# A change to a kernel

A Trainium2 kernel in raw Bass. Each change is traced through the code before it is run; then its result is given, and at the end why.

## The inputs

The reference program's inputs, by name, type and shape:

~~~text
L0_attn_x: float32 [8, 512, 128]
L0_attn_w_qkv: float32 [128, 3072]
L0_attn_w_out: float32 [1024, 128]
L0_attn_b_out: float32 [128]
L0_ffn_norm_gamma: float32 [128]
L0_ffn_slot_norm_gamma: float32 [128]
L0_ffn_slot_embeds: float32 [8, 64, 128]
L0_ffn_w1: float32 [8, 128, 512]
L0_ffn_b1: float32 [8, 512]
L0_ffn_w2: float32 [8, 512, 128]
L0_ffn_b2: float32 [8, 128]
L1_attn_w_kv_down: float32 [128, 128]
L1_attn_w_kv_up: float32 [128, 2048]
L1_attn_w_q: float32 [128, 1024]
L1_attn_w_out: float32 [1024, 128]
L1_ffn_gate_w: float32 [128, 8]
L1_ffn_w1: float32 [8, 128, 512]
L1_ffn_b1: float32 [8, 512]
L1_ffn_w2: float32 [8, 512, 128]
L1_ffn_b2: float32 [8, 128]
~~~

## The kernel

This version passes the check below. Parts that the changes do not touch are left out, as marked.

~~~python
from contextlib import ExitStack
import numpy as np
import concourse.bass as bass
from concourse import mybir
P = 128
B, T, D = 8, 512, 128
TT = T // P
NT = B * TT
H, DH = 16, 64
E_SLOT, S_SLOT = 8, 64
SLOTS = E_SLOT * S_SLOT
E_MOE, TOPK = 8, 2
# ... lines 13 to 22 left out
PAIRS = H // 2
N_PAIRS = B * PAIRS
HALF = B // 2
CAUSAL = TT * (TT + 1) // 2 * P
PROB_AT = {3: 0, 2: 512, 0: 896, 1: 1024}
SHIFTS = ((0, 3), (1, 3), (0, 2), (0, 0), (1, 2), (1, 0), (0, 1), (1, 1))
TURNS = (((0, 0),), ((0, 1), (0, 3)), ((1, 0),), ((1, 1), (1, 3)), ((0, 2), (1, 2)))
PT_AT = {(0, 0): 0, (0, 1): 512, (0, 3): 896, (1, 0): 1024, (1, 1): 1536, (1, 3): 1920, (0, 2): 2048, (1, 2): 2304}
# ... lines 31 to 33 left out
class Core:
    def __init__(self, nc, ctx):
        self.nc, self.ctx, self.in_use = nc, ctx, []
        self.x = self.sb("x_tokens", [P, NT, D])
        self.ident = self.sb("ident", [P, P])
        self.tile_stats = self.sb("tile_stats", [P, NT, 6])
        self.early = self.sb("early", [P, 2, 2, HID])
        self.pair_hi = self.sb("pair_hi", [P, B, T], F32R)
        self.pair_lo = self.sb("pair_lo", [P, B, T], F32R)
# ... lines 43 to 47 left out
        self.bank = [ctx.enter_context(nc.psum_tensor(f"bank{i}", [P, 512], F32)) for i in range(8)]
    def sb(self, name, shape, dt=F32, ctx=None):
        return (ctx or self.ctx).enter_context(self.nc.sbuf_tensor(name, shape, dt))
    def sem(self, name):
        self.in_use.append(self.nc.alloc_semaphore(name=name))
        return self.in_use[-1]
    def end_phase(self):
        self.nc.clear_and_free_semaphores(self.in_use)
        self.nc.all_engine_barrier()
        self.in_use = []
# ... lines 58 to 60 left out
class Links:
    def __init__(self, engine, semaphore):
        self.engine, self.semaphore, self.count = engine, semaphore, 0
    def __call__(self, ins):
        self.count += 1
        ins.then_inc(self.semaphore, 1)
        self.engine.wait_ge(self.semaphore, self.count)
def norm_chain(core, dve, link, st, tiles, s_var, s_root, turn, rms=False):
    nc, bn = core.nc, core.tile_stats[:, tiles]
    mean, var, ve, a, rstd, root = (st[k][:, tiles] for k in ("mean", "var", "ve", "a", "rstd", "root"))
# ... lines 71 to 85 left out
def norm_root(core, act, st, tiles, s_var, s_root, turn):
    act.wait_ge(s_var, turn)
    core.nc.scalar.activation(st["root"][:, tiles], st["ve"][:, tiles], ACT.Sqrt).then_inc(s_root, 1)
ALL = slice(0, NT)
def stats_buffers(core, ctx, pre):
    st = {k: core.sb(f"{pre}_{k}", [P, NT], ctx=ctx) for k in ("mean", "var", "ve", "a", "rstd", "root")}
    return st
class Attention:
    def __init__(self, core, ctx, pre, w, alibi, qk):
        def sb(name, shape, dt=F32):
# ... lines 96 to 194 stand in the diff
    turn0, turn1 = bank[6:8]
    slopes = [float(s) for s in alibi_slopes()]
    turn_to = (turn0, turn1, turn0, ys[0], turn1)
    def score_at(u, i):
        return {3: xs[u][:, 0:512], 2: ys[u][:, 0:384], 0: ys[u][:, 384:512], 1: zs[u][:, 0:256]}[i]
    with ExitStack() as ctx:
        def sb(name, shape, dt=F32):
            return core.sb(f"{pre}_{name}", shape, dt, ctx)
        def sem(name):
            return core.sem(f"{pre}a_{name}")
        wo = sb("wo", [P, PAIRS, D])
        rel = sb("rel", [P, T])
        xt_seq = sb("xt_seq", [P, 2, T], F32R)
# ... lines 208 to 216 left out
        s_xt = [sem(f"xt{j}_in") for j in range(TT)]
        s_q, s_k, s_qh, s_kh = sem("q_ready"), sem("k_ready"), sem("q_hi"), sem("k_hi")
        s_ql, s_kl = sem("q_lo"), sem("k_lo")
        s_v, s_vc = sem("v_ready"), sem("v_copied")
        s_s, s_sh, s_e = sem("scores"), sem("shifted"), sem("exps")
        s_inv, s_n = sem("inv_ready"), sem("normed")
        s_t, s_td, s_ta = sem("turned"), sem("turns_by_vector"), sem("turns_by_scalar")
# ... lines 224 to 238 stand in the diff
            slot(0, 0, "SVP")
            slot(0, 1, "STVP")
# ... lines 241 to 247 left out
        def seq(b, k):
            return b + k // PAIRS
        with nc.Block() as block:
            @block.sync
            def _(sp):
                def tokens(b, j):
# ... lines 254 to 263 stand in the diff
                with sp.Fori(1, B) as b:
                    for j in range(TT):
                        sp.wait_ge(s_v, PAIRS * b - 3 + j)
# ... lines 267 to 287 stand in the diff
                    to, done = (xs[0], s_q) if i == 0 else (xs[1], s_k)
                    if past(n):
                        pe.wait_ge(s_sh, 8 * (n - 1) + 1 + i)
                    hi, lo = (w_split[:, i, h, P * p:P * p + P] for h in range(2))
# ... lines 292 to 294 left out
                    pe.matmul(to[:], lo, xh, start=False, stop=True).then_inc(done, 1)
                def values(b, k):
                    n = PAIRS * b + k
                    half, j = (k + 2) // 4 % 2, (k + 2) % 4
                    if past(n + 1):
                        pe.wait_ge(s_sh, 8 * n + 8)
# ... lines 301 to 312 stand in the diff
                    pe.wait_ge(s_kl, n + 1)
                    for i in (0, 3, 2, 1):
                        for u in range(2):
# ... lines 316 to 321 left out
                            if i == 1 and u == 1:
                                pe.wait_ge(s_vc, min(n + 2, N_PAIRS) if isinstance(n, int) else n + 2)
# ... lines 324 to 336 left out
                def turn(b, k, c):
# ... lines 338 to 340 left out
                    if c == 0 and past(n):
# ... lines 342 to 349 stand in the diff
                        if not isinstance(n, int) or n + 1 < N_PAIRS:
# ... lines 351 to 361 left out
                def sum_values(b, k):
# ... lines 363 to 370 left out
                    for j in range(TT):
                        for u in range(2):
                            at = PT_AT[u, j]
# ... lines 374 to 388 left out
                def slot(b, k, work):
# ... lines 390 to 408 left out
                    if "A" in work:
# ... lines 410 to 418 stand in the diff
                def exponential(b, k, o):
                    n, ring = PAIRS * b + k, k % 2
# ... lines 421 to 425 left out
                def turn_copy(b, k, c):
                    act.wait_ge(s_t, 5 * (PAIRS * b + k) + c + 1)
                    nc.scalar.copy(pt[:, k % 2, 512 * c:512 * c + 512], turn_to[c][:]).then_inc(s_ta, 1)
                def q_high(b, k):
                    act.wait_ge(s_q, PAIRS * b + k + 1)
                    nc.scalar.copy(q_pair[:, k % 2, 0], xs[0][:]).then_inc(s_qh, 1)
                def k_high(b, k):
                    act.wait_ge(s_k, PAIRS * b + k + 1)
                    nc.scalar.copy(k_pair[:, k % 2, 0], xs[1][:]).then_inc(s_kh, 1)
                def v_copy(b, k):
                    act.wait_ge(s_v, PAIRS * b + k + 3)
                    nc.scalar.copy(v[:, (k + 2) // 4 % 2, (k + 2) % 4], zs[1][:]).then_inc(s_vc, 1)
                def av_copy(b, k):
                    act.wait_ge(s_a, PAIRS * b + k + 1)
# ... lines 440 to 448 stand in the diff
                    if "S" in work:
                        exponential(b, k, 0)
                    if "T" in work:
# ... lines 452 to 469 left out
                    if "T" in work:
# ... lines 471 to 479 stand in the diff
                def shift(b, k, o):
                    n, ring = PAIRS * b + k, k % 2
                    u, i = SHIFTS[o]
                    at, size = PROB_AT[i], P * (i + 1)
                    dve.wait_ge(s_s, 6 * n + (1, 2, 3, 3, 4, 4, 5, 6)[o])
                    dve.sem_inc(s_go, 1)
# ... lines 486 to 512 left out
                def add_output(b, k):
                    n, at = PAIRS * b + k, seq(b, k)
# ... lines 515 to 518 left out
                    nc.vector.tensor_tensor(rows, rows, ys[1][:], ALU.add).then_inc(s_x, 1)
                    if k % PAIRS == PAIRS - 1:
                        dve.wait_ge(s_x, n + 1)
                        for t in range(TT):
# ... lines 523 to 546 stand in the diff
                        q_low(b, k + 1)
                    if "T" in work:
# ... lines 549 to 552 left out
                        k_low(b, k + 1)
# ... lines 554 to 562 stand in the diff
    link(nc.vector.tensor_tensor(a, y, y, ALU.mult))
    link(nc.vector.tensor_tensor(a, a, v, ALU.mult))
    link(nc.vector.tensor_scalar(a, a, -0.5, 1.5, ALU.mult, ALU.add))
# ... lines 566 to 568 left out
def soft_moe(core, pre, w, spare, att=None):
    nc, x = core.nc, core.x
    with ExitStack() as ctx:
        def sb(name, shape, dt=F32):
            return core.sb(f"{pre}_{name}", shape, dt, ctx)
# ... lines 574 to 583 left out
        else:
            combine_and_prepare(core, pre, combine_t, expert_out, half_inv, att)
        core.end_phase()
def load_expert(sp, core, w, e, u, done):
# ... lines 588 to 596 stand in the diff
    turned, ring, turn_ring, sums = bank[0], bank[1:5], bank[5:7], bank[7]
    with ExitStack() as ctx:
        def sb(name, shape, dt=F32):
            return core.sb(f"{pre}_{name}", shape, dt, ctx)
        def sem(name):
            return core.sem(f"{pre}d_{name}")
        st = stats_buffers(core, ctx, pre + "_st")
# ... lines 604 to 614 left out
        s_stat, s_chain, s_var, s_root = sem("stats"), sem("chain"), sem("var"), sem("root")
# ... lines 616 to 621 left out
        s_seen = sem("z_seen")
# ... lines 623 to 634 left out
            def _(sp):
                for e in range(2):
                    load_expert(sp, core, w, e, e, s_early)
                sp.wait_ge(s_early, 16 * 4)
# ... lines 639 to 661 left out
                        ins = nc.vector.tensor_scalar(z[:, s, t], x[:, k], st["mean"][:, k, None], st["rstd"][:, k, None],
                                                      ALU.subtract, ALU.mult)
# ... lines 664 to 831 left out
    nc, bank = core.nc, core.bank
# ... lines 833 to 835 left out
        def sb(name, shape, dt=F32):
            return core.sb(f"{pre}_{name}", shape, dt, ctx)
        def sem(name):
            return core.sem(f"{pre}e_{name}")
# ... lines 840 to 846 left out
        s_seen = sem("w1_seen")
# ... lines 848 to 850 left out
        def steps(step, loop):
            step(0, 0, "F")
            step(1, 1, "FS")
            with loop(1, E_SLOT // 2) as i:
                step(2 * i, 0, "FS")
                step(2 * i + 1, 1, "FS")
            step(E_SLOT, 0, "S")
        with nc.Block() as block:
            @block.sync
            def _(sp):
                with sp.Fori(1, E_SLOT // 2) as i:
                    for u in range(2):
                        sp.wait_ge(s_w1l, 2 * i + u - 1)
                        sp.wait_ge(s_w2l, 2 * i + u - 1)
                        load_expert(sp, core, w, 2 * i + u, u, s_w[u])
# ... lines 866 to 904 left out
                def step(e, u, work):
                    if "F" in work:
                        first_layer(e, u)
                    if "S" in work:
                        second_layer(e - 1, 1 - u)
# ... lines 910 to 952 left out
    nc, x, ident, bank = core.nc, core.x, core.ident, core.bank
    turned, out = bank[0:3], bank[3:6]
    ST = SLOTS // P
    with ExitStack() as ctx:
        def sb(name, shape, dt=F32):
            return core.sb(f"{pre}_{name}", shape, dt, ctx)
        def sem(name):
            return core.sem(f"{pre}c_{name}")
        out_rows = sb("out_rows", [P, 3, ST, D])
        s_t, s_tc, s_mix, s_x = sem("outs_turned"), sem("outs_copied"), sem("mixed"), sem("x_added")
        s_stat = sem("stats")
# ... lines 964 to 988 left out
            def _(act):
                for b in range(B):
                    act.wait_ge(s_t, b + 1)
                    if b >= 3:
                        act.wait_ge(s_mix, b - 2)
                    nc.scalar.copy(out_rows[:, b % 3].rearrange("p k d -> p (k d)"), turned[b % 3][:]).then_inc(s_tc, 1)
            @block.vector
            def _(dve):
                def stats(b):
                    dve.wait_ge(s_x, TT * (b + 1))
                    for k in range(TT * b, TT * (b + 1)):
                        nc.vector.bn_stats(core.tile_stats[:, k], x[:, k]).then_inc(s_stat, 1)
# ... lines 1001 to 1010 left out
def combine_and_prepare(core, pre, combine_t, expert_out, half_inv, att):
    nc, x, ident, bank = core.nc, core.x, core.ident, core.bank
    turned, out, xt_bank = bank[0:3], bank[3:6], bank[6:8]
    xt_hi, xt_lo, w_split = core.pair_hi, core.pair_lo, att.w_split
    ST = SLOTS // P
    with ExitStack() as ctx:
        def sb(name, shape, dt=F32):
            return core.sb(f"{pre}_{name}", shape, dt, ctx)
        def sem(name):
            return core.sem(f"{pre}c_{name}")
        out_rows = sb("out_rows", [P, 3, ST, D])
        wq, wk = (core.early[:, i].rearrange("p a c -> p (a c)") for i in range(2))
        wv = sb("wv", [P, H * DH])
        q_scale = sb("q_scale", [P, H])
        bout = sb("bout", [P, D])
        st = stats_buffers(core, ctx, pre + "_first")
        xn = sb("xn", [P, HALF, TT, D])
        first_tiles = slice(0, TT * HALF)
        s_t, s_tc, s_mix, s_x = sem("outs_turned"), sem("outs_copied"), sem("mixed"), sem("x_added")
        s_q_in, s_k_in, s_v_in = sem("wq_in"), sem("wk_in"), sem("wv_in")
        s_bout_in = sem("bout_in")
        s_seen, s_qs, s_wh, s_wl = sem("weights_seen"), sem("q_scaled"), sem("weights_hi"), sem("weights_lo")
        s_stat, s_chain, s_var, s_root = sem("stats"), sem("chain"), sem("var"), sem("root")
        s_xn, s_turned, s_xh, s_xl = sem("xn_ready"), sem("x_turned"), sem("xt_hi"), sem("xt_lo")
        s_bias = sem("bias_added")
        with nc.Block() as block:
            @block.sync
            def _(sp):
                sp.dma_start(q_scale[:], att.w["q_scale"]).then_inc(s_q_in, 16)
                sp.dma_start(wq, att.qk[0]).then_inc(s_q_in, 16)
                sp.dma_start(wk, att.qk[1]).then_inc(s_k_in, 16)
                sp.dma_start(wv[:], att.w["qkv"][:, 2 * H * DH:3 * H * DH]).then_inc(s_v_in, 16)
                sp.dma_start(bout[:], att.w["b_out"].rearrange("(o d) -> o d", o=1)
                             .broadcast_to([P, D])).then_inc(s_bout_in, 16)
# ... lines 1045 to 1062 left out
            def _(pe):
# ... lines 1064 to 1070 left out
                def turn_tokens(b):
                    pe.wait_ge(s_xn, b + 1)
                    if b >= 2:
                        pe.wait_ge(s_xl, b - 1)
                    for t in range(TT):
                        ins = pe.transpose(xt_bank[b % 2][:, P * t:P * t + P], xn[:, b, t], ident[:])
                    ins.then_inc(s_turned, 1)
                turn(0)
                turn(1)
                for b in range(B):
# ... lines 1081 to 1085 left out
                    for t in range(TT):
                        cols = slice(P * t, P * t + P)
                        for k in range(ST):
# ... lines 1089 to 1099 stand in the diff
                    act.wait_ge(s_t, b + 1)
                    if b >= 3:
                        act.wait_ge(s_mix, b - 2)
                    nc.scalar.copy(out_rows[:, b % 3].rearrange("p k d -> p (k d)"), turned[b % 3][:]).then_inc(s_tc, 1)
                def weights_high(at, part, arrived, count):
                    act.wait_ge(arrived, count)
                    nc.scalar.copy(w_split[:, at, 0], part).then_inc(s_wh, 1)
                def xt_high(b):
                    act.wait_ge(s_turned, b + 1)
                    nc.scalar.copy(xt_hi[:, b], xt_bank[b % 2][:]).then_inc(s_xh, 1)
# ... lines 1110 to 1122 left out
            def _(dve):
                def add(b):
# ... lines 1125 to 1130 left out
                def stats(b):
                    dve.wait_ge(s_x, TT * (b + 1))
                    for k in range(TT * b, TT * (b + 1)):
                        nc.vector.bn_stats(core.tile_stats[:, k], x[:, k]).then_inc(s_stat, 1)
                def normed(b):
                    for k in range(TT * b, TT * (b + 1)):
                        ins = nc.vector.tensor_scalar(xn[:, b, k % TT], x[:, k], st["mean"][:, k:k + 1],
                                                      st["rstd"][:, k:k + 1], ALU.subtract, ALU.mult)
                    ins.then_inc(s_xn, 1)
                def xt_low(b):
# ... lines 1141 to 1168 stand in the diff
            return core.sb(f"{pre}_{name}", shape, dt, ctx)
        xt_hi, xt_lo = core.pair_hi, core.pair_lo
# ... lines 1171 to 1181 stand in the diff
        def sb(name, shape, dt=F32):
            return core.sb(f"{pre}_{name}", shape, dt, ctx)
        def sem(name):
            return core.sem(f"{pre}r_{name}")
        st = stats_buffers(core, ctx, pre + "_st")
        xn = sb("xn", [P, U, TT, D])
# ... lines 1188 to 1202 left out
        s_in = sem("inputs_in")
        s_stat, s_chain, s_var, s_root = sem("stats"), sem("chain"), sem("var"), sem("root")
        s_xn, s_t, s_ones = sem("xn_ready"), sem("turned"), sem("ones")
# ... lines 1206 to 1220 stand in the diff
                link = Links(dve, s_chain)
                norm_chain(core, dve, link, st, ALL, s_var, s_root, 1)
                def normed(b):
                    if b >= U:
                        dve.wait_ge(s_t, b - U + 1)
                    for k in range(TT * b, TT * (b + 1)):
                        ins = nc.vector.tensor_scalar(xn[:, b % U, k % TT], x[:, k], st["mean"][:, k:k + 1],
                                                      st["rstd"][:, k:k + 1], ALU.subtract, ALU.mult)
                    ins.then_inc(s_xn, 1)
# ... lines 1230 to 1256 left out
                dve.sem_inc(s_dg, 1)
                dve.wait_ge(s_mix, 1)
                link(nc.vector.tensor_copy(mix[:], bank[6][:, 0:TOPK * B]))
# ... lines 1260 to 1265 stand in the diff
                    if b >= U:
                        act.wait_ge(s_sum, b - U + 1)
                    nc.scalar.activation(xt_full[:, b % U], bank[b % U][:], ACT.Copy,
                                         accum_out=sums[:, b:b + 1]).then_inc(s_sum, 1)
# ... lines 1270 to 1277 stand in the diff
                        pe.wait_ge(s_lo, b - U + 1)
                    for t in range(TT):
# ... lines 1280 to 1282 left out
                pe.wait_ge(s_in, 48)
                pe.matmul(bank[5][0:B, 0:E_MOE], sums[:], gate[:], start=True, stop=True).then_inc(s_lg, 1)
# ... lines 1285 to 1295 stand in the diff
        def sb(name, shape, dt=F32):
            return core.sb(f"{pre}_{name}", shape, dt, ctx)
        def sem(name):
            return core.sem(f"{pre}x_{name}")
# ... lines 1300 to 1308 left out
        y_t = sb("y_t", [P, 2, T])
        s_w = [[sem(f"seq{s}_expert{k}_in") for k in range(TOPK)] for s in range(2)]
# ... lines 1311 to 1317 stand in the diff
        def loaded(b, s):
            return 16 * (b - s) + 32
        def steps(first, step, last, loop):
            first()
            with loop(0, B // 2 - 1) as i:
                step(2 * i + 1, 1)
                step(2 * i + 2, 0)
            step(B - 1, 1)
            last()
        with nc.Block() as block:
            @block.sync
            def _(sp):
# ... lines 1330 to 1336 left out
                def load_biases(experts, s):
                    for k, e in enumerate(experts):
                        sp.dma_start(bias[:, s, k], biases[:, e]).then_inc(s_bias[s], 16)
                for b in range(2):
# ... lines 1341 to 1348 stand in the diff
                        experts = experts_of(b)
                        sp.wait_ge(s_w1l, TOPK * (b - 1))
                        sp.wait_ge(s_w2l, TOPK * (b - 1))
# ... lines 1352 to 1359 stand in the diff
                        sp.dma_start(out[:, bass.ts(b, TT)], x[:, bass.ts(b, TT)]).then_inc(s_out, 16)
                    sp.wait_ge(s_out, 16 * B)
            @block.gpsimd
            def _(pool):
                def split_w1(b, s, k):
# ... lines 1365 to 1368 left out
                    pool.sem_inc(s_seen, 1)
                    nc.gpsimd.tensor_copy(w1_hi[:, k], w1[:, s, k]).then_inc(s_w1h, 1)
                    pool.wait_ge(s_w1h, j + 1)
                    nc.gpsimd.tensor_tensor(w1_lo[:, k], w1[:, s, k], w1_hi[:, k].bitcast(F32),
                                            ALU.subtract).then_inc(s_w1l, 1)
# ... lines 1374 to 1380 stand in the diff
                    j = TOPK * b + k
# ... lines 1382 to 1411 left out
                def first():
                    first_layer(0, 0)
                    first_layer(0, 1)
                    second_layer(0, 0, 0)
                def step(b, s):
                    first_layer(b, 0)
                    second_layer(b - 1, 1 - s, 1)
                    first_layer(b, 1)
                    turn_back(b - 1, 1 - s)
                    second_layer(b, s, 0)
# ... lines 1422 to 1448 left out
                def first():
                    gelus(0, 0, 0)
                    gelus(0, 0, 1)
                def step(b, s):
                    gelus(b, s, 0)
                    copy_out(b - 1, 1 - s)
                    gelus(b, s, 1)
# ... lines 1456 to 1496 left out
                def first():
                    split_w2(0, 0, 0)
                    remainders(0, 0)
                    split_w2(0, 0, 1)
                    mix_b2(0, 0)
                    remainders(0, 1)
# ... lines 1503 to 1511 left out
def load_stream(core, tokens, identity, w):
    PARTS = 4
    part = NT // PARTS
    ST = SLOTS // P
    nc, ident, bank = core.nc, core.ident, core.bank
    gammas, emb_hi, emb_lo, b1_t, b2_t = core.gammas, core.emb_hi, core.emb_lo, core.b1_t, core.b2_t
    with ExitStack() as ctx:
        def sb(name, shape, dt=F32):
            return core.sb(f"l_{name}", shape, dt, ctx)
# ... lines 1521 to 1528 left out
        s_emb_in, s_ident, s_in, s_stat = core.sem("embeds_in"), core.sem("identity_in"), core.sem("inputs_in"), core.sem("x_stats")
        s_chain, s_norm2, s_norm = core.sem("chain"), core.sem("norm2"), core.sem("norm")
# ... lines 1531 to 1583 left out
            def _(act):
                act.wait_ge(s_norm2, 1)
                nc.scalar.activation(norm[:], norm2[:], ACT.Sqrt).then_inc(s_norm, 1)
                act.wait_ge(s_bt, 1)
                nc.scalar.copy(b1_t[:], bank[1][:, 0:E_SLOT * HB]).then_inc(s_btc, 1)
                nc.scalar.copy(b2_t[:], bank[1][:, P:P + E_SLOT]).then_inc(s_btc, 1)
# ... lines 1590 to 1600 left out
def build(nc, a, out):
    with ExitStack() as ctx:
        core = Core(nc, ctx)
# ... lines 1604 to 1607 left out
        top = {k: a["L1_ffn_" + k] for k in ("gate_w", "w1", "b1", "w2", "b2")}
        qk = (a["L0_attn_w_qkv"][:, 0:H * DH], a["L0_attn_w_qkv"][:, H * DH:2 * H * DH])
        with ExitStack() as inner:
            att = Attention(core, inner, "a1", {"qkv": a["L0_attn_w_qkv"], "out": a["L0_attn_w_out"],
                                                "b_out": a["L0_attn_b_out"], "rel": a["distance"],
                                                "q_scale": a["q_scale"]}, True, qk)
            soft_moe(core, "s1", soft, att.w_split, att)
            attention(core, att)
# ... lines 1616 to 1626 stand in the diff
    return {
# ... lines 1628 to 1646 left out
~~~

## The check

Each version is built for the chip and then run in the instruction-level simulator with its race detector on. The run must end, and the outputs must be finite and agree with the reference within bounds. A version can fail by a data race, a semaphore race, a deadlock, NaN or inf, wrong values, a read of memory that it has not written, or a refusal by the build. The simulator fills memory that was never written with NaN and refuses most reads of bytes that still belong to an earlier tile.

## Change 1, to the kernel above

~~~diff
--- before.py
+++ after.py
@@ -96,99 +96,14 @@
             return core.sb(f"{pre}_{name}", shape, dt, ctx)
         self.pre, self.w, self.alibi, self.qk = pre, w, alibi, qk
         self.w_split = sb("w_split", [P, 3, 2, H * DH], F32R)
+        if not alibi:
+            self.kv = sb("kv", [P, 2, H * DH])
 def attention(core, att):
-    xt_hi, xt_lo = core.pair_hi, core.pair_lo
-    if not att.alibi:
-        prepare(core, att.pre, att.w, xt_hi, xt_lo, att.w_split)
-        core.end_phase()
-    attend(core, att, xt_hi, xt_lo, rest=range(HALF, B) if att.alibi else ())
+    attend(core, att, core.pair_hi, core.pair_lo, range(HALF if att.alibi else 0, B))
     core.end_phase()
-def prepare(core, pre, w, xt_hi, xt_lo, w_split):
-    nc, x, ident, bank = core.nc, core.x, core.ident, core.bank
-    with ExitStack() as ctx:
-        def sb(name, shape, dt=F32):
-            return core.sb(f"{pre}_{name}", shape, dt, ctx)
-        def sem(name):
-            return core.sem(f"{pre}p_{name}")
-        st = stats_buffers(core, ctx, pre + "_st")
-        xn = sb("xn", [P, 4, TT, D])
-        wq, wk = (core.early[:, i].rearrange("p a c -> p (a c)") for i in range(2))
-        wv = sb("wv", [P, H * DH])
-        wkd = sb("wkd", [P, P])
-        wkd_t = sb("wkd_t", [P, P])
-        s_in = sem("first_in")
-        s_stat, s_chain, s_var, s_root = sem("stats"), sem("chain"), sem("var"), sem("root")
-        s_xn, s_turned, s_xh, s_xl = sem("xn_ready"), sem("turned"), sem("xt_hi"), sem("xt_lo")
-        s_wh, s_wl = sem("weights_hi"), sem("weights_lo")
-        s_kd, s_kdt, s_kv = sem("kd_turned"), sem("kd_copied"), sem("kv_multiplied")
-        parts = ((0, wq, slice(0, 1024)),) + tuple(
-            (1 + c // 2, bank[c][:], slice(512 * (c % 2), 512 * (c % 2) + 512)) for c in range(4))
-        with nc.Block() as block:
-            @block.sync
-            def _(sp):
-                sp.dma_start(wkd[:], w["kv_down"]).then_inc(s_in, 16)
-                sp.dma_start(wv[:], w["kv_up"][:, H * DH:2 * H * DH]).then_inc(s_in, 16)
-            @block.vector
-            def _(dve):
-                norm_chain(core, dve, Links(dve, s_chain), st, ALL, s_var, s_root, 1)
-                def normed(b):
-                    if b >= 4:
-                        dve.wait_ge(s_turned, b - 3)
-                    for k in range(TT * b, TT * (b + 1)):
-                        ins = nc.vector.tensor_scalar(xn[:, b % 4, k % TT], x[:, k], st["mean"][:, k:k + 1],
-                                                      st["rstd"][:, k:k + 1], ALU.subtract, ALU.mult)
-                    ins.then_inc(s_xn, 1)
-                normed(0)
-                normed(1)
-                for b in range(B):
-                    if b + 2 < B:
-                        normed(b + 2)
-                    dve.wait_ge(s_xh, b + 1)
-                    nc.vector.tensor_tensor(xt_lo[:, b], bank[4 + b % 4][:], xt_hi[:, b].bitcast(F32),
-                                            ALU.subtract).then_inc(s_xl, 1)
-                    if b < len(parts):
-                        at, part, cols = parts[b]
-                        dve.wait_ge(s_wh, b + 1)
-                        if at == 0:
-                            nc.vector.scalar_tensor_tensor(out=w_split[:, 0, 1, cols], in0=part, scalar=DH ** -0.5,
-                                                           in1=w_split[:, 0, 0, cols].bitcast(F32), op0=ALU.mult,
-                                                           op1=ALU.subtract).then_inc(s_wl, 1)
-                        else:
-                            nc.vector.tensor_tensor(w_split[:, at, 1, cols], part, w_split[:, at, 0, cols].bitcast(F32),
-                                                    ALU.subtract).then_inc(s_wl, 1)
-            @block.scalar
-            def _(act):
-                act.wait_ge(s_kd, 1)
-                nc.scalar.copy(wkd_t[:], bank[7][:, 0:P]).then_inc(s_kdt, 1)
-                norm_root(core, act, st, ALL, s_var, s_root, 1)
-                for i, (at, part, cols) in enumerate(parts):
-                    if at == 0:
-                        nc.scalar.mul(w_split[:, 0, 0, cols], part, DH ** -0.5).then_inc(s_wh, 1)
-                    else:
-                        act.wait_ge(s_kv, i)
-                        nc.scalar.copy(w_split[:, at, 0, cols], part).then_inc(s_wh, 1)
-                for b in range(B):
-                    act.wait_ge(s_turned, b + 1)
-                    nc.scalar.copy(xt_hi[:, b], bank[4 + b % 4][:]).then_inc(s_xh, 1)
-            @block.tensor
-            def _(pe):
-                pe.wait_ge(s_in, 32)
-                pe.transpose(bank[7][:, 0:P], wkd[:], ident[:]).then_inc(s_kd, 1)
-                pe.wait_ge(s_kdt, 1)
-                for c in range(4):
-                    up = (wk, wv[:])[c // 2]
-                    pe.matmul(bank[c][:], wkd_t[:], up[:, 512 * (c % 2):512 * (c % 2) + 512], start=True,
-                              stop=True).then_inc(s_kv, 1)
-                for b in range(B):
-                    pe.wait_ge(s_xn, b + 1)
-                    if b >= 4:
-                        pe.wait_ge(s_xl, b - 3)
-                    for t in range(TT):
-                        ins = pe.transpose(bank[4 + b % 4][:, P * t:P * t + P], xn[:, b % 4, t], ident[:])
-                    ins.then_inc(s_turned, 1)
 def past(value):
     return not isinstance(value, int) or value > 0
-def attend(core, att, xt_hi, xt_lo, rest=()):
+def attend(core, att, xt_hi, xt_lo, rest):
     nc, x, ident, bank = core.nc, core.x, core.ident, core.bank
     pre, alibi, w_split = att.pre, att.alibi, att.w_split
     xs, ys, zs = bank[0:2], bank[2:4], bank[4:6]
@@ -224,15 +139,19 @@
         s_a, s_ac, s_o, s_x = sem("av_ready"), sem("av_copied"), sem("out_ready"), sem("x_added")
         s_stat, s_go = sem("stats"), sem("scores_seen")
         s_rel, s_wo = sem("rel_in"), sem("wo_in")
-        if rest:
+        if alibi:
             bout = sb("bout", [P, D])
             s_bout = sem("bout_in")
-            st = stats_buffers(core, ctx, pre + "_rest")
-            xn = sb("xn", [P, HALF, TT, D])
-            rest_tiles = slice(TT * HALF, NT)
-            s_chain, s_var, s_root = sem("chain"), sem("var"), sem("root")
-            s_xn, s_turned, s_xh, s_xl = sem("xn_ready"), sem("x_turned"), sem("xt_hi"), sem("xt_lo")
-            s_bias = sem("bias_added")
+        st = stats_buffers(core, ctx, pre + "_rest")
+        xn = sb("xn", [P, 2, TT, D])
+        rest_tiles = slice(TT * rest[0], NT)
+        s_chain, s_var, s_root = sem("chain"), sem("var"), sem("root")
+        s_xn, s_turned, s_xh, s_xl = sem("xn_ready"), sem("x_turned"), sem("xt_hi"), sem("xt_lo")
+        s_bias = sem("bias_added")
+        def rest_at(b, k):
+            if not isinstance(b, int) or b != 0 or 2 + 2 * k >= len(rest):
+                return ()
+            return (2 + 2 * k, 3 + 2 * k)
         def slots(slot, loop):
             slot(-1, 6, "V")
             slot(-1, 7, "VP")
@@ -254,10 +173,12 @@
                     tile = slice(P * j, P * j + P)
                     sp.dma_start(xt_seq[:, 0, tile].bitcast(F32), xt_hi[:, b, tile].bitcast(F32)).then_inc(s_xt[j], 16)
                     sp.dma_start(xt_seq[:, 1, tile].bitcast(F32), xt_lo[:, b, tile].bitcast(F32)).then_inc(s_xt[j], 16)
+                sp.dma_start(rel[:], att.w["rel"]).then_inc(s_rel, 16)
+                if rest[0] == 0:
+                    sp.wait_ge(s_xl, 1)
                 for j in range(TT):
                     tokens(0, j)
-                sp.dma_start(rel[:], att.w["rel"]).then_inc(s_rel, 16)
-                if rest:
+                if alibi:
                     sp.dma_start(bout[:], att.w["b_out"].rearrange("(o d) -> o d", o=1)
                                  .broadcast_to([P, D])).then_inc(s_bout, 16)
                 sp.dma_start(wo[:], att.w["out"].rearrange("(n p) c -> p n c", p=P)).then_inc(s_wo, 16)
@@ -267,21 +188,23 @@
                         tokens(b, j)
             @block.gpsimd
             def _(pool):
-                if rest:
+                if alibi:
                     pool.wait_ge(s_bout, 16)
-                for j, b in enumerate(rest):
-                    pool.wait_ge(s_xn, j + 1)
-                    tiles = x[:, TT * b:TT * (b + 1)]
-                    nc.gpsimd.tensor_tensor(tiles, tiles, bout[:, None, :].broadcast_to([P, TT, D]),
-                                            ALU.add).then_inc(s_bias, 1)
+                    for j, b in enumerate(rest):
+                        pool.wait_ge(s_xn, j + 1)
+                        tiles = x[:, TT * b:TT * (b + 1)]
+                        nc.gpsimd.tensor_tensor(tiles, tiles, bout[:, None, :].broadcast_to([P, TT, D]),
+                                                ALU.add).then_inc(s_bias, 1)
             @block.tensor
             def _(pe):
                 def turn_rest(j):
                     pe.wait_ge(s_xn, j + 1)
-                    if j >= 2:
+                    if 2 <= j < 4:
                         pe.wait_ge(s_xl, j - 1)
+                    if j >= 4:
+                        pe.wait_ge(s_td, j - 3)
                     for t in range(TT):
-                        ins = pe.transpose((turn0, turn1)[j % 2][:, P * t:P * t + P], xn[:, j, t], ident[:])
+                        ins = pe.transpose((turn0, turn1)[j % 2][:, P * t:P * t + P], xn[:, j % 2, t], ident[:])
                     ins.then_inc(s_turned, 1)
                 def project(b, k, i):
                     n, p = PAIRS * b + k, k % PAIRS
@@ -301,12 +224,15 @@
                     else:
                         if past(n + 2):
                             pe.wait_ge(s_vc, n + 2)
-                    pe.wait_ge(s_xt[j], 32 * (seq(b, k + 2) + 1))
                     cols, tile = slice(T * half, T * half + T), slice(P * j, P * j + P)
-                    pe.matmul(zs[1][:], xt_seq[:, 0, tile], w_split[:, 2, 0, cols], start=True, stop=False)
-                    pe.matmul(zs[1][:], xt_seq[:, 1, tile], w_split[:, 2, 0, cols], start=False, stop=False)
-                    pe.matmul(zs[1][:], xt_seq[:, 0, tile], w_split[:, 2, 1, cols], start=False,
-                              stop=True).then_inc(s_v, 1)
+                    if isinstance(n, int) and n < 2:
+                        hi, lo = xt_hi[:, 0, tile], xt_lo[:, 0, tile]
+                    else:
+                        pe.wait_ge(s_xt[j], 32 * (seq(b, k + 2) + 1))
+                        hi, lo = xt_seq[:, 0, tile], xt_seq[:, 1, tile]
+                    pe.matmul(zs[1][:], hi, w_split[:, 2, 0, cols], start=True, stop=False)
+                    pe.matmul(zs[1][:], lo, w_split[:, 2, 0, cols], start=False, stop=False)
+                    pe.matmul(zs[1][:], hi, w_split[:, 2, 1, cols], start=False, stop=True).then_inc(s_v, 1)
                 def scores(b, k):
                     n, ring = PAIRS * b + k, k % 2
                     pe.wait_ge(s_ql, n + 1)
@@ -342,8 +268,8 @@
                         pe.wait_ge(s_td, 2 * n - 1)
                     if c == 1 and past(n):
                         pe.wait_ge(s_td, 2 * n)
-                    if c < 2 and rest and not past(n):
-                        pe.wait_ge(s_xl, HALF - 1 + c)
+                    if c < 2 and isinstance(n, int) and 2 * n + 4 <= len(rest):
+                        pe.wait_ge(s_xl, 2 * n + 3 + c)
                     if c == 2:
                         pe.wait_ge(s_ta, 3 * n + 1)
                     if c == 3:
@@ -410,9 +336,14 @@
                         sum_values(b, k - 2)
                     if isinstance(b, int) and b == 0 and k == 2:
                         pe.wait_ge(s_wo, 16)
-                    if rest and isinstance(b, int) and b == 0 and k == 0:
-                        for j in range(HALF):
+                    if isinstance(b, int) and b == -1 and k == PAIRS - 1:
+                        for j in range(1 if rest[0] == 0 else 0, 2):
                             turn_rest(j)
+                    for j in rest_at(b, k):
+                        turn_rest(j)
+                if rest[0] == 0:
+                    turn_rest(0)
+                    pe.wait_ge(s_xl, 1)
                 slots(slot, pe.Fori)
             @block.scalar
             def _(act):
@@ -440,9 +371,10 @@
                     nc.scalar.copy(av_t[:], zs[0][:]).then_inc(s_ac, 1)
                 def rest_high(j):
                     act.wait_ge(s_turned, j + 1)
-                    nc.scalar.copy(xt_hi[:, HALF + j], (turn0, turn1)[j % 2][:]).then_inc(s_xh, 1)
-                if rest:
-                    norm_root(core, act, st, rest_tiles, s_var, s_root, 1)
+                    nc.scalar.copy(xt_hi[:, rest[j]], (turn0, turn1)[j % 2][:]).then_inc(s_xh, 1)
+                norm_root(core, act, st, rest_tiles, s_var, s_root, 1)
+                if rest[0] == 0:
+                    rest_high(0)
                 def slot(b, k, work):
                     if "O" in work:
                         av_copy(b, k - 3)
@@ -471,9 +403,11 @@
                         turn_copy(b, k - 1, 3)
                     if "V" in work:
                         v_copy(b, k)
-                    if rest and isinstance(b, int) and b == 0 and k == 0:
-                        for j in range(HALF):
+                    if isinstance(b, int) and b == -1 and k == PAIRS - 1:
+                        for j in range(1 if rest[0] == 0 else 0, 2):
                             rest_high(j)
+                    for j in rest_at(b, k):
+                        rest_high(j)
                 slots(slot, act.Fori)
             @block.vector
             def _(dve):
@@ -523,24 +457,29 @@
                             tile = TT * at + t
                             nc.vector.bn_stats(core.tile_stats[:, tile], x[:, tile]).then_inc(s_stat, 1)
                 def normed(j):
+                    if j >= 2:
+                        dve.wait_ge(s_turned, j - 1)
                     for t in range(TT):
-                        tile = TT * (HALF + j) + t
-                        ins = nc.vector.tensor_scalar(xn[:, j, t], x[:, tile], st["mean"][:, tile:tile + 1],
+                        tile = TT * rest[j] + t
+                        ins = nc.vector.tensor_scalar(xn[:, j % 2, t], x[:, tile], st["mean"][:, tile:tile + 1],
                                                       st["rstd"][:, tile:tile + 1], ALU.subtract, ALU.mult)
                     ins.then_inc(s_xn, 1)
                 def rest_low(j):
                     dve.wait_ge(s_xh, j + 1)
-                    nc.vector.tensor_tensor(xt_lo[:, HALF + j], (turn0, turn1)[j % 2][:],
-                                            xt_hi[:, HALF + j].bitcast(F32), ALU.subtract).then_inc(s_xl, 1)
-                if rest:
-                    norm_chain(core, dve, Links(dve, s_chain), st, rest_tiles, s_var, s_root, 1)
-                    for j in range(HALF):
-                        normed(j)
+                    nc.vector.tensor_tensor(xt_lo[:, rest[j]], (turn0, turn1)[j % 2][:],
+                                            xt_hi[:, rest[j]].bitcast(F32), ALU.subtract).then_inc(s_xl, 1)
+                norm_chain(core, dve, Links(dve, s_chain), st, rest_tiles, s_var, s_root, 1)
+                normed(0)
+                normed(1)
+                if rest[0] == 0:
+                    rest_low(0)
                 dve.wait_ge(s_rel, 16)
                 def slot(b, k, work):
                     if "S" in work:
                         for o in range(8):
                             shift(b, k, o)
+                    for j in rest_at(b, k):
+                        normed(j)
                     if "T" in work:
                         turn_copy(b, k - 1, 2)
                     if "P" in work:
@@ -554,9 +493,12 @@
                     if "S" in work:
                         invert(b, k)
                         scale(b, k)
-                    if rest and isinstance(b, int) and b == 0 and k == 0:
-                        for j in range(HALF):
+                    if isinstance(b, int) and b == -1 and k == PAIRS - 1:
+                        for j in range(1 if rest[0] == 0 else 0, 2):
                             rest_low(j)
+                    for j in rest_at(b, k):
+                        rest_low(j)
+                    if alibi and isinstance(b, int) and b == 0 and k == 2:
                         dve.wait_ge(s_bias, HALF)
                 slots(slot, dve.Fori)
 def refine_root(nc, link, y, v, a):
@@ -588,9 +530,6 @@
     sp.dma_start(core.early[:, u, 0], w["w1"][e]).then_inc(done, 16)
     sp.dma_start(core.early[:, u, 1].rearrange("p (k d) -> p k d", d=D),
                  w["w2"][e].rearrange("(k p) d -> p k d", p=P)).then_inc(done, 16)
-def load_qk(sp, core, w, done):
-    for i, cols in enumerate(w):
-        sp.dma_start(core.early[:, i].rearrange("p a c -> p (a c)"), cols).then_inc(done, 16)
 def dispatch(core, pre, w, spare, combine_t, slots_hi, slots_lo, half_inv):
     nc, x, ident, bank = core.nc, core.x, core.ident, core.bank
     ST = SLOTS // P
@@ -1089,11 +1028,12 @@
                             ins = pe.matmul(out[b % 3][:, cols], combine_t[:, b, k, cols], out_rows[:, b % 3, k],
                                             start=k == 0, stop=k == ST - 1)
                     ins.then_inc(s_mix, 1)
-                    if b == B - 2:
+                    if b == HALF + 1:
                         turn_tokens(0)
                         turn_tokens(1)
-                for b in range(2, HALF):
-                    turn_tokens(b)
+                    if b == HALF + 2:
+                        turn_tokens(2)
+                        turn_tokens(3)
             @block.scalar
             def _(act):
                 def rows_copy(b):
@@ -1141,28 +1081,28 @@
                     dve.wait_ge(s_xh, b + 1)
                     nc.vector.tensor_tensor(xt_lo[:, b], xt_bank[b % 2][:], xt_hi[:, b].bitcast(F32),
                                             ALU.subtract).then_inc(s_xl, 1)
-                for b in range(HALF + 1):
+                for b in range(HALF):
                     add(b)
-                    if b > 0:
-                        stats(b - 1)
+                    stats(b)
                 dve.wait_ge(s_stat, TT * HALF)
                 norm_chain(core, dve, Links(dve, s_chain), st, first_tiles, s_var, s_root, 1)
+                add(HALF)
                 normed(0)
                 normed(1)
+                stats(HALF)
                 add(HALF + 1)
-                stats(HALF)
                 normed(2)
-                add(HALF + 2)
+                normed(3)
                 stats(HALF + 1)
-                normed(3)
                 xt_low(0)
                 xt_low(1)
-                add(HALF + 3)
+                add(HALF + 2)
                 stats(HALF + 2)
-                stats(HALF + 3)
                 xt_low(2)
                 xt_low(3)
-def top_moe(core, pre, w, next_qk=(), out=None):
+                add(HALF + 3)
+                stats(HALF + 3)
+def top_moe(core, pre, w, att=None, out=None):
     nc, x, ident, bank = core.nc, core.x, core.ident, core.bank
     with ExitStack() as ctx:
         def sb(name, shape, dt=F32):
@@ -1171,11 +1111,11 @@
         biases = sb("biases", [P, E_MOE, HB + 1])
         mix = sb("mix", [P, TOPK * B])
         choice = sb("choice", [1, B * 8], U32)
-        route(core, pre, w, xt_hi, xt_lo, biases, mix, choice)
+        route(core, pre, w, xt_hi, xt_lo, biases, mix, choice, att)
         core.end_phase()
-        chosen_experts(core, pre, w, xt_hi, xt_lo, biases, mix, choice, next_qk, out)
+        chosen_experts(core, pre, w, xt_hi, xt_lo, biases, mix, choice, att, out)
         core.end_phase()
-def route(core, pre, w, xt_hi, xt_lo, biases, mix, choice):
+def route(core, pre, w, xt_hi, xt_lo, biases, mix, choice, att):
     nc, x, ident, bank = core.nc, core.x, core.ident, core.bank
     U = 4
     with ExitStack() as ctx:
@@ -1206,15 +1146,34 @@
         s_sum, s_hi, s_lo = sem("summed"), sem("xt_hi"), sem("xt_lo")
         s_lg, s_neg, s_exp = sem("logits"), sem("neg_max"), sem("exp")
         s_bt, s_ix, s_dg, s_mix, s_ch = sem("biases_turned"), sem("index"), sem("diag"), sem("mix"), sem("choice_in")
+        if att is not None:
+            wkd, wkd_t = sb("wkd", [P, P]), sb("wkd_t", [P, P])
+            wv = sb("wv", [P, H * DH])
+            wq, wk = (core.early[:, i].rearrange("p a c -> p (a c)") for i in range(2))
+            kv_bank = (bank[7], bank[0], bank[1], bank[2])
+            s_kv_in, s_q_in = sem("kv_weights_in"), sem("q_weights_in")
+            s_kd, s_kdt, s_kv = sem("kd_turned"), sem("kd_copied"), sem("kv_multiplied")
+            s_full, s_wh, s_qs, s_seen = sem("kv_copied"), sem("weights_hi"), sem("q_scaled"), sem("q_seen")
         with nc.Block() as block:
             @block.sync
             def _(sp):
                 sp.dma_start(gate[:], w["gate_w"]).then_inc(s_in, 16)
                 sp.dma_start(b1_rows[:], w["b1"].rearrange("e (k p) -> (e k) p", p=P)).then_inc(s_in, 16)
                 sp.dma_start(b2_rows[:], w["b2"]).then_inc(s_in, 16)
+                if att is not None:
+                    sp.dma_start(wkd[:], att.w["kv_down"]).then_inc(s_kv_in, 16)
+                    sp.dma_start(wk, att.qk[1]).then_inc(s_kv_in, 16)
+                    sp.dma_start(wv[:], att.w["kv_up"][:, H * DH:2 * H * DH]).then_inc(s_kv_in, 16)
+                    sp.dma_start(wq, att.qk[0]).then_inc(s_q_in, 16)
                 sp.wait_ge(s_ix, 1)
                 sp.dma_start(choice[0:1, :].rearrange("o (b k) -> o b k", b=B), index[:]).then_inc(s_ch, 16)
                 sp.wait_ge(s_ch, 16)
+            @block.gpsimd
+            def _(pool):
+                if att is not None:
+                    pool.wait_ge(s_q_in, 16)
+                    pool.sem_inc(s_seen, 1)
+                    nc.gpsimd.tensor_scalar(wq, wq, DH ** -0.5, None, ALU.mult).then_inc(s_qs, 1)
             @block.vector
             def _(dve):
                 nc.vector.memset(ones[:], 1.0).then_inc(s_ones, 1)
@@ -1260,6 +1219,9 @@
             @block.scalar
             def _(act):
                 norm_root(core, act, st, ALL, s_var, s_root, 1)
+                if att is not None:
+                    act.wait_ge(s_kd, 1)
+                    nc.scalar.copy(wkd_t[:], bank[7][:, 0:P]).then_inc(s_kdt, 1)
                 for b in range(B):
                     act.wait_ge(s_t, b + 1)
                     nc.scalar.copy(xt_hi[:, b], bank[b % U][:]).then_inc(s_hi, 1)
@@ -1270,8 +1232,19 @@
                 act.wait_ge(s_neg, 1)
                 nc.scalar.activation(prob[:], logit[:], ACT.Exp, bias=neg[:, 0:1], scale=1.0,
                                      accum_out=total[:, 0:1]).then_inc(s_exp, 1)
+                if att is not None:
+                    for c in range(4):
+                        cols = slice(T * (c % 2), T * (c % 2) + T)
+                        act.wait_ge(s_kv, c + 1)
+                        nc.scalar.copy(att.w_split[:, 1 + c // 2, 0, cols], kv_bank[c][:]).then_inc(s_wh, 1)
+                        nc.scalar.copy(att.kv[:, c // 2, cols], kv_bank[c][:]).then_inc(s_full, 1)
+                    act.wait_ge(s_qs, 1)
+                    nc.scalar.copy(att.w_split[:, 0, 0], wq).then_inc(s_wh, 1)
             @block.tensor
             def _(pe):
+                if att is not None:
+                    pe.wait_ge(s_kv_in, 48)
+                    pe.transpose(bank[7][:, 0:P], wkd[:], ident[:]).then_inc(s_kd, 1)
                 for b in range(B):
                     pe.wait_ge(s_xn, b + 1)
                     if b >= U:
@@ -1285,11 +1258,19 @@
                 pe.transpose(bank[4][:, 0:E_MOE * HB], b1_rows[:], ident[0:E_MOE * HB, 0:E_MOE * HB])
                 pe.transpose(bank[4][:, E_MOE * HB:E_MOE * (HB + 1)], b2_rows[:],
                              ident[0:E_MOE, 0:E_MOE]).then_inc(s_bt, 1)
+                if att is not None:
+                    pe.wait_ge(s_kdt, 1)
+                    for c in range(4):
+                        if c > 0:
+                            pe.wait_ge(s_lo, U + c)
+                        up = (wk, wv[:])[c // 2]
+                        pe.matmul(kv_bank[c][:], wkd_t[:], up[:, T * (c % 2):T * (c % 2) + T], start=True,
+                                  stop=True).then_inc(s_kv, 1)
                 pe.wait_ge(s_ones, 1)
                 pe.wait_ge(s_dg, 1)
                 pe.matmul(bank[6][:, 0:TOPK * B], ones[0:B, :], diag[:].rearrange("p k b -> p (k b)"),
                           start=True, stop=True).then_inc(s_mix, 1)
-def chosen_experts(core, pre, w, xt_hi, xt_lo, biases, mix, choice, next_qk, out):
+def chosen_experts(core, pre, w, xt_hi, xt_lo, biases, mix, choice, att, out):
     nc, x, ident, bank = core.nc, core.x, core.ident, core.bank
     hidden, out_t, back = bank[0:4], bank[4:6], bank[6:8]
     with ExitStack() as ctx:
@@ -1311,7 +1292,7 @@
         s_bias = [sem("biases0_in"), sem("biases1_in")]
         s_w1h, s_w1l, s_w2h, s_w2l = sem("w1_hi"), sem("w1_lo"), sem("w2_hi"), sem("w2_lo")
         s_seen, s_stat = sem("w1_seen"), sem("stats")
-        s_qk, s_out = sem("next_qk_in"), sem("stored")
+        s_out, s_wl = sem("stored"), sem("weights_lo")
         s_b2p, s_b2 = sem("b2_part"), sem("b2_mixed")
         s_h, s_g, s_hh, s_hl = sem("hidden"), sem("gelu"), sem("hid_hi"), sem("hid_lo")
         s_y, s_yc, s_bk, s_x = sem("out_summed"), sem("out_copied"), sem("turned_back"), sem("x_added")
@@ -1341,8 +1322,6 @@
                     experts = experts_of(b)
                     load_weights(experts, b)
                     load_biases(experts, b)
-                if next_qk:
-                    load_qk(sp, core, next_qk, s_qk)
                 with sp.Fori(1, B // 2) as i:
                     for s in range(2):
                         b = 2 * i + s
@@ -1352,8 +1331,6 @@
                         load_weights(experts, s)
                         sp.wait_ge(s_yc, b)
                         load_biases(experts, s)
-                if next_qk:
-                    sp.wait_ge(s_qk, 32)
                 if out is not None:
                     with sp.Fori(0, B) as b:
                         sp.wait_ge(s_x, 2 + b + 1)
@@ -1374,7 +1351,14 @@
                 def step(b, s):
                     split_w1(b, s, 0)
                     split_w1(b, s, 1)
-                steps(lambda: step(0, 0), step, lambda: None, pool.Fori)
+                def first():
+                    step(0, 0)
+                    if att is not None:
+                        wq = core.early[:, 0].rearrange("p a c -> p (a c)")
+                        for at, full in ((0, wq), (1, att.kv[:, 0]), (2, att.kv[:, 1])):
+                            nc.gpsimd.tensor_tensor(att.w_split[:, at, 1], full, att.w_split[:, at, 0].bitcast(F32),
+                                                    ALU.subtract).then_inc(s_wl, 1)
+                steps(first, step, lambda: None, pool.Fori)
             @block.tensor
             def _(pe):
                 def first_layer(b, k):
@@ -1616,11 +1600,11 @@
         with ExitStack() as inner:
             soft_moe(core, "s2", soft, core.sb("s2_spare", [P, 3, 2, H * DH], F32R, inner))
         qk = (a["L1_attn_w_q"], a["L1_attn_w_kv_up"][:, 0:H * DH])
-        top_moe(core, "t1", top, qk)
         with ExitStack() as inner:
-            attention(core, Attention(core, inner, "a2", {"kv_up": a["L1_attn_w_kv_up"],
-                                                          "kv_down": a["L1_attn_w_kv_down"],
-                                                          "out": a["L1_attn_w_out"], "rel": a["causal"]}, False, qk))
+            att = Attention(core, inner, "a2", {"kv_up": a["L1_attn_w_kv_up"], "kv_down": a["L1_attn_w_kv_down"],
+                                                "out": a["L1_attn_w_out"], "rel": a["causal"]}, False, qk)
+            top_moe(core, "t1", top, att)
+            attention(core, att)
         top_moe(core, "t2", top, out=out.rearrange(as_tiles, p=P))
 def constants():
     gap = np.arange(T)[None, :] - (T - P) - np.arange(P)[:, None]
~~~

### Trace

1. Hunks in order.
- Attention: adds `kv` [P,2,1024] without alibi. `prepare` goes. `attend` gets `rest` = 4..7 (alibi) or 0..7.
- attend setup: stats and `xn` [P,2,TT,D] for both kinds, plus `rest_at`.
- sync: `rel` moves first, then a wait on s_xl before tokens(0). gpsimd: bias under alibi only.
- tensor: `turn_rest` waits on s_xl or s_td and uses xn[j%2]. `values` reads xt_hi/xt_lo directly for n<2. `turn` has new s_xl counts.
- scalar and vector: rest work spread over slots (-1,7), (0,0), (0,1), (0,2).
- load_qk removed. combine_and_prepare: PE and DVE reordered.
- route: kv and q weights, banks 7,0,1,2, a pool block. chosen_experts: remainders of w_split on the pool.
- build: att is allocated before t1.

2. `rest_at`. Alibi has len 4: k=0 gives (2,3), and k=1 has 4>=4, so (). Without alibi: k=0 (2,3), k=1 (4,5), k=2 (6,7), k=3 (). Slot (-1,7) does 0,1 or only 1, and 0 is then done before the slots. Each j occurs once, ascending, on all three engines, so s_xn, s_turned, s_xh and s_xl each reach j+1 at item j.

3. Start without alibi. DVE runs norm_chain (ACT runs norm_root first), then normed(0) and normed(1), and then rest_low(0) waits s_xh 1. ACT rest_high(0) waits s_turned 1. PE turn_rest(0) waits s_xn 1. There is no cycle. PE then waits s_xl 1, and so does SP before `tokens(0, j)`. With alibi, sequence 0 comes from combine_and_prepare across the barrier.

4. `values` with n<2: n=-2,-1,0,1 gives j=0,1,2,3 and half 0, sequence 0. The direct slices xt_hi[:,0,tile] are the same data that xt_seq would hold. At n=2, j=0 waits s_xt[0]>=32 with seq(0,4)=0. At n=6, seq=1 gives 64. Could SP overwrite xt_seq early? For b=1, j=0 it waits s_v>=5, which is the matmul at n=2, itself behind s_xt[0]>=32. j=3 waits 8, n=5. Closed.

5. Does tokens(1,j) read xt_lo[:,1] before it is written? s_v 5 comes in slot (0,2). PE's slot (0,1) has turn n=0, c=0/1 waiting s_xl>=3 and 4, later than rest_low(1) at 2. Sequence 7 needs s_xl 8, waited at n=2, c=1 (2*2+3+1=8). SP asks for b=7 at s_v 53 and up. Ordered through PE.

6. Turn banks. turn0 takes c=0 and c=2, turn1 takes c=1 and c=4.
- turn_rest(2)/(3), end of slot (0,0), wait s_xl 1/2. No probability turn has run yet, since that slot's work is "SVP".
- Turns of n=0 wait s_xl 3/4.
- turn_rest(4)/(5), end of slot (0,1), wait s_td 1/2. The vector copies c=2 (turn0) and c=4 (turn1): the existing waits 2n-1 for c=0 and 2n for c=1 agree with that. ACT's c=0 copy precedes PE's c=2 through `pe.wait_ge(s_ta, 3 * n + 1)`. The corresponding wait for c=4 is left out, but that turn itself needs it.
- Turns of n=1 wait s_xl 5/6. turn_rest(6)/(7) wait s_td 3/4. Turns of n=2 wait 7/8. n=3 gives 10>8 and needs no further wait.
With alibi, n=0 has 4<=4 and waits 3/4; n=1 waits for none, and none is outstanding. The PSUM page makes simultaneous access of one bank by two engines an error, and these waits order every reader before the next writer.

7. xn with two buffers: normed(2) waits s_turned 1, normed(3) waits 2, normed(4) waits 3, normed(7) waits 6. Each is the transpose of j-2, the previous user of the buffer. Slot (0,1), deadlock question: PE's end waits s_xn 5 and s_td 1,2. DVE reaches normed(4) after its shifts, needing s_turned 3 from PE's slot (0,0), and then makes the copies. rest_low stands after DVE's turn, q and k work, and rest_high after ACT's. Nothing earlier in either slot needs this slot's turn_rest. No cycle.

8. x in place. add_output runs three pairs behind (`av_copy(b, k - 3)`), so first in slot (0,3), while the last normed is in slot (0,2). Pool bias touches sequence 4+j only after s_xn j+1, and `dve.wait_ge(s_bias, HALF)` at (0,2) precedes DVE's additions to sequences 4..7.

9. combine_and_prepare. DVE: add and stats 0..3 give s_stat exactly 16, then norm_chain, add(4), normed 0,1, stats(4), add(5), normed 2,3, stats(5), low 0,1, add(6), stats(6), low 2,3, add(7), stats(7). Each stats(b) waits s_x 4(b+1) from the add before it, so the same-engine read-after-write that the VectorE page warns of is covered. PE: mix 5, tokens 0,1, mix 6, tokens 2,3, mix 7.
- add(5) needs s_mix 6, raised before turn_tokens(0).
- turn_tokens(0) needs s_xn 1, raised before add(5).
- low(0) needs s_xh 1. add(6) needs s_mix 7, raised before turn_tokens(2).
- turn_tokens(2),(3) need s_xn 3,4 and s_xl 1,2, all before add(6). add(7) needs s_mix 8, after them.
The ACT order is left out. Its printed row-copy waits are s_t and s_mix up to 5. PE had its turns (0) and (1) ahead of the loop; if the loop's hidden lines keep that lead of two, turn(7) is issued at b=5 before turn_tokens(0), and the row copies finish. The printed lines show no cycle.

10. route banks. kv_bank is 7,0,1,2. Bank 7 is transposed, copied by ACT (s_kdt), then written at c=0. c=1 on bank 0 waits s_lo 5 (last user b=4), c=2 on bank 1 waits 6, c=3 on bank 2 waits 7. Does the ACT sum copy still read bank 0? The logits matmul, earlier on PE, reads `sums[:]`; its wait is left out, but PE's own reuse of a bank at b>=U relies on s_lo alone, the same kind of reuse. PE writes banks 4, 5, 6 otherwise, so bank 7 is free of it.

11. route order. ACT waits s_kd early, and PE raises it first after s_kv_in 48 = three full DMAs. ACT's s_kv waits come after its exp, while PE issues the kv matmuls before waiting s_dg, so no cycle arises. Pool scales wq in SBUF after s_q_in 16, and ACT reads it after s_qs. Every operand of the pool is SBUF, legal for it. Scaling by 1/8 is exact.

12. chosen_experts. The pool reads early[:,0] (scaled q), kv[:,0] and kv[:,1], and w_split[:,0..2,0], all written in route before the barrier. The old load into `early` in this phase is removed, together with its s_qk wait. K uses c=0,1 to index 1, V uses c=2,3 to index 2: names match. Remainders end before attend's barrier. s_wl needs no waiter.

13. Space. attend without alibi gains kv 8 KiB, xn 4 KiB and stats 0.75 KiB, below the 16 KiB xn plus bout and stats that the alibi run held before on the same base. t1 gains 32 KiB while s2 already ran with a 24 KiB spare; the exact t1 total cannot be formed. x, pair_hi/lo and early come to about 56 KiB of 208, leaving much room. A remaining hidden use of load_qk cannot be seen.

14. Weighing: no fault is found. The riskiest new access is turn_rest(4..7) writing the turn banks amid probability turns, closed by `pe.wait_ge(s_td, j - 3)` and by the s_xl waits 2n+3+c. What remains is the hidden ACT order in combine_and_prepare and the t1 space. The forecast is a pass.

Verdict before the run: it passes the check (chance of passing: 85 in 100).

### Result

The version failed with a data race.

~~~text
PsumBankConflict: PSUM bank conflict (core 0): PE WRITE(bank6) and the earlier DVE READ(bank6) both use PSUM bank 6, partitions 0-31, and nothing orders them: the earlier instruction is DVE instruction #3097 and engine PE is only synchronized with DVE instructions through #3096.
Prior Instruction I-13313 : DVE TensorTensor wait:S[a2a_xt_hi]>=7 out=[dt.float32r@pair_lo_set+3072:[[4096, 128], [1, 512]]] in=[dt.float32@bank6_set:[[512, 128], [1, 512]], dt.float32@pair_hi_set+3072:[[4096, 128], [1, 512]]] op=AluOpType.subtract  update:S[a2a_xt_lo]++1
Current Instruction I-10934 :  PE Matmult wait:S[a2a_turns_by_vector]>=R[PE_tmp_10931] out=[dt.float32@bank6_set:[[512, 128], [1, 128]]] in=[dt.float32@ident_set:[[128, 128], [1, 128]], dt.float32@a2_prob_set+896:[[5120, 128], [1, 128]]] start_tensor_calc=True stop_tensor_calc=True is_transpose=True tile_size=(128, 128) tile_position=(0, 0) 
~~~

## Trying a fix

The message is about pair 2 of `a2`. The DVE read of `bank6` waits for `a2a_xt_hi` 7, so it is `rest_low(6)`. The PE write is `turn(b, 2, 0)`, reading `prob` at 896. Its `a2a_turns_by_vector` count sits in a register, so `n` is not an int. `isinstance(n, int) and 2 * n + 4 <= len(rest)` is then false, and the waits for `s_xl` 7 and 8 that step 6 counts on are never emitted. The remaining `s_td` count, `2 * n - 1` = 3, is met by a copy that DVE makes before `rest_low(6)` in slot (0,2). PE must wait for both last remainders before these turns, c=1 on `bank[7]` included. Inside `turn` the waits keep their intended place, after the work that precedes the turns.

~~~diff
--- before.py
+++ after.py
@@ -269,5 +269,7 @@
                     if c == 1 and past(n):
                         pe.wait_ge(s_td, 2 * n)
-                    if c < 2 and isinstance(n, int) and 2 * n + 4 <= len(rest):
+                    if c < 2 and not isinstance(n, int):
+                        pe.wait_ge(s_xl, len(rest) - 1 + c)
+                    elif c < 2 and 2 * n + 4 <= len(rest):
                         pe.wait_ge(s_xl, 2 * n + 3 + c)
                     if c == 2:
~~~

Register turns now wait for `s_xl` 7 and 8 without alibi, and 3 and 4 with it, so both turn banks are read before PE rewrites them. Later iterations find the counts already reached. `rest_low(7)` needs only `turn_rest(7)` and `rest_high(7)` from slot (0,2), which precede these turns, so no cycle appears. The wait also orders the sequence 7 remainder before SP loads it. A second fault later in `a2` or `t2` remains possible. Chance of passing: 88 in 100.

The patched version passed the check.

The pass confirms that PE lacked the waits for items 6 and 7 before the loop's turns, and the patch cures the fault. The message names item 6 alone; item 7 stood behind the same guard. The patched version was not run on a chip. That the loop starts with the turns of pair 2 rests on left-out lines. With alibi the new waits ask for 3 and 4, which `turn` at n=0 has already awaited, so they add no order there. A wait after `turn_rest(7)` would be another place (not run).

## Why change 1 failed

The Trainium skill's PSUM page decides the case: a TensorE write and a VectorE read of one bank and quadrant at once raise `PSUM_COLLISION`. On a chip a colliding read can return wrong data, and the early write could also replace the tokens before `rest_low(6)` reads them (not run). Before the change, all rest turns stood in slot (0,0), and the wait at `not past(n)` fell on a pair whose n is an integer, so it was emitted before the first turn of each bank.

The trace in hindsight. Step 6 went wrong: "Turns of n=2 wait 7/8". It put n = 2 into `2 * n + 3 + c` without testing the guard `isinstance(n, int)` in the slot that turns pair 2. Step 5 leaned on the same absent wait ("waited at n=2, c=1"). Step 14 then closed the riskiest access with it.

The printed `slots` starts with unrolled slots such as `slot(0, 1, "STVP")` and takes a `loop`. `turn` serves the previous pair, and `rest_at` puts items 6 and 7 in slot (0,2), the last slot before the loop.

Step 13 also miscounts: the old `xn` of [P, HALF, TT, D] is 8 KiB, not 16. With `bout` and the statistics it is 9.25 KiB, so the new 12.75 KiB is more, not less. The patched version passed with that space.

To carry over. When a wait that protects a shared buffer is emitted only under `isinstance(n, int)`, check whether the first later use of that buffer still has an integer n. If it falls in the loop and no wait emitted before the loop already orders it, something else must, such as a wait emitted for register values of n too.
